# Edge gather: one tile of selected batches moved from the GpSimd indirect gathers to row DMAs issued by ScalarE, with one held batch fewer

A Trainium2 kernel in raw Bass, reviewed for correctness before it was run.

## The reference

~~~python
import numpy as np
import jax
import jax.numpy as jnp
def _softmax(x, axis=-1):
    return jax.nn.softmax(x, axis=axis)
def _gelu(x):
    return jax.nn.gelu(x, approximate=True)
def _silu(x):
    return jax.nn.silu(x)
def _sigmoid(x):
    return jax.nn.sigmoid(x)
def _layernorm(x, axis=-1, eps=1e-05):
    m = jnp.mean(x, axis=axis, keepdims=True)
    v = jnp.var(x, axis=axis, keepdims=True)
    return (x - m) / jnp.sqrt(v + eps)
def _scatter_add(tgt, idx, src, axis=0):
    return tgt.at[idx].add(src)
def _segment_sum(src, seg, n):
    return jax.ops.segment_sum(src, seg, n)
kernel_name = 'mk_gnn_resnorm_d1_gnn_r8_b42399'
def setup_inputs(seed: int=0):
    np.random.seed(seed)
    _w = jnp.asarray
    def _rec_inputs():
        import jax
        import jax.numpy as jnp
        _gk = jax.random.key(seed)
        x = -0.000202 + 1 * jax.random.normal(jax.random.fold_in(_gk, 1), (12500, 128), jnp.float32)
        _s = jax.random.randint(jax.random.fold_in(_gk, 2), (200000,), 0, 12500, jnp.int32)
        _d = jax.random.randint(jax.random.fold_in(_gk, 3), (200000,), 0, 12500, jnp.int32)
        _loop = jnp.arange(12500, dtype=jnp.int32)
        src = jnp.concatenate([_s, _d, _loop])
        dst = jnp.concatenate([_d, _s, _loop])
        _o = jnp.argsort(dst, stable=True)
        src = src[_o]
        dst = dst[_o]
        return (x, src, dst)
    x, src, dst = _rec_inputs()
    def _L0_gnn_setup():
        import jax, jax.numpy as jnp
        import numpy as np
        N_NODES = 6250
        N_EDGES = 100000
        IN_FEAT = 128
        OUT_FEAT = 128
        key = jax.random.key(seed)
        ks = jax.random.split(key, 9)
        s = 1.0 / np.sqrt(IN_FEAT)
        return {'x': jax.random.normal(ks[0], (N_NODES, IN_FEAT), dtype=jnp.float32), 'src': jax.random.randint(ks[1], (N_EDGES,), 0, N_NODES), 'dst': jax.random.randint(ks[2], (N_EDGES,), 0, N_NODES), 'W1': jax.random.uniform(ks[3], (IN_FEAT, OUT_FEAT), jnp.float32, -s, s), 'b1': jax.random.uniform(ks[4], (OUT_FEAT,), jnp.float32, -s, s), 'W2': jax.random.uniform(ks[5], (OUT_FEAT, 1), jnp.float32, -s, s), 'b2': jax.random.uniform(ks[6], (1,), jnp.float32, -s, s), 'W4': jax.random.uniform(ks[7], (IN_FEAT, OUT_FEAT), jnp.float32, -s, s), 'b4': jax.random.uniform(ks[8], (OUT_FEAT,), jnp.float32, -s, s)}
    _L0_gnn_all = _L0_gnn_setup()
    _L0_gnn_in = {k: v for k, v in _L0_gnn_all.items() if k in ('W1', 'b1', 'W2', 'b2', 'W4', 'b4')}
    del _L0_gnn_all
    return {'x': x, 'src': src, 'dst': dst, 'L0_gnn_W1': _L0_gnn_in['W1'], 'L0_gnn_b1': _L0_gnn_in['b1'], 'L0_gnn_W2': _L0_gnn_in['W2'], 'L0_gnn_b2': _L0_gnn_in['b2'], 'L0_gnn_W4': _L0_gnn_in['W4'], 'L0_gnn_b4': _L0_gnn_in['b4']}
def reference(x, src, dst, L0_gnn_W1, L0_gnn_b1, L0_gnn_W2, L0_gnn_b2, L0_gnn_W4, L0_gnn_b4):
    import jax
    import jax.numpy as jnp
    def _L0_gnn_ref(x, src, dst, W1, b1, W2, b2, W4, b4):
        import jax, jax.numpy as jnp
        import numpy as np
        N_NODES = 6250
        N_EDGES = 100000
        IN_FEAT = 128
        OUT_FEAT = 128
        n_nodes = x.shape[0]
        theta = x[dst] - x[src]
        w = jax.nn.sigmoid(jax.nn.relu(theta @ W1 + b1) @ W2 + b2)
        w_theta = w * theta
        agg = jax.ops.segment_sum(w_theta, dst, num_segments=n_nodes)
        indeg = jax.ops.segment_sum(jnp.ones((dst.shape[0], 1), x.dtype), dst, num_segments=n_nodes)
        return agg + indeg * (x @ W4 + b4)
    x = _layernorm(x + _L0_gnn_ref(x, src, dst, L0_gnn_W1, L0_gnn_b1, L0_gnn_W2, L0_gnn_b2, L0_gnn_W4, L0_gnn_b4), axis=-1)
    return x
_drawn_inputs = setup_inputs
def setup_inputs(seed=0):
    import zlib
    import numpy as np
    out = dict(_drawn_inputs(seed))
    spreads = {}
    factors = {'L0_gnn_b1': 26.638}
    for name, (base, spread) in spreads.items():
        noise = np.random.default_rng([zlib.crc32(name.encode()), seed]).standard_normal(out[name].shape)
        drawn = base * np.exp(spread * noise) if base else spread * noise
        out[name] = jnp.asarray(drawn.astype(out[name].dtype))
    for name, factor in factors.items():
        out[name] = (out[name] * factor).astype(out[name].dtype)
    return out
~~~

## The kernel before

This version passed the check below.

Parts that the change does not touch are left out, as marked.

~~~python
import concourse.bass as bass
from concourse import mybir
from contextlib import ExitStack
FP32 = mybir.dt.float32
BF16 = mybir.dt.bfloat16
I32 = mybir.dt.int32
ALU = mybir.AluOpType
ACT = mybir.ActivationFunctionType
AX = mybir.AxisListType
P = 128
F = 128
EPS = 1e-5
ROUND = 12582912.0
BT = 7
NB = 4
K = BT * NB
CHUNK = K * P
BATCH = BT * P
NEAR = 42
WK = 3 * NEAR
SW = F + 2
RB = 6
SB = 3
SLOTS = 4
DB = 2
HELD = 21
EARLY = 3
PACE = {10: 12, 13: 18, 16: 24}
PAIRS = (BT + 1) // 2
STEPS = 4
GT = 4
COLS = 8
BANKS = 6
STAGES = 4
GU = 4
ZR = 10
class Sizes:
    def __init__(self, nodes, edges):
        self.nodes, self.edges = nodes, edges
        self.chunks = edges // CHUNK
        self.batches = self.chunks * NB
        left = edges - self.chunks * CHUNK
        assert 0 < left <= BATCH
        self.left = left
        self.full_tiles = edges // P
        self.last_rows = edges - self.full_tiles * P
        assert 0 < self.last_rows < P
        self.tiles = self.full_tiles + 1
        self.tail_tiles = self.tiles - self.chunks * K
        self.last_base = nodes - P
        self.gp = max(n for n in range(1, P) if edges % (n * GU) == 0 and nodes % (n * GU) == 0)
        self.edge_turns = edges // (self.gp * GU)
        self.node_tiles = nodes // self.gp
        self.tp = max(n for n in range(1, P + 1) if nodes % (n * GT) == 0)
        self.each = nodes // self.tp
        self.groups = self.each // GT
        self.held = [(h + 1) * self.batches // (HELD + 1) for h in range(HELD)]
        assert min(b - a for a, b in zip([0] + self.held, self.held)) > PAIRS * STEPS and self.groups > 16
class Chain:
    def __init__(self, eng, sem, before):
        self.eng, self.sem, self.count = eng, sem, before
    def __call__(self, ins):
        ins.then_inc(self.sem, 1)
        self.count = self.count + 1
        self.eng.wait_ge(self.sem, self.count)
def wait(eng, sem, value):
    if value > 0:
        eng.wait_ge(sem, value)
def build(nc, x, src, dst, W1, b1, W2, b2, W4, b4, x_cols, x_turned, src_tiles, dst_tiles, firsts, out):
    z = Sizes(x.shape[0], src.shape[0])
    with ExitStack() as ctx:
        def sb(name, shape, dt=FP32):
            return ctx.enter_context(nc.sbuf_tensor(name, shape, dt))
        def ps(name, shape, dt=FP32):
            return ctx.enter_context(nc.psum_tensor(name, shape, dt))
        def sem(name):
            return ctx.enter_context(nc.semaphore(name))
        def sems(name, n):
            return [sem(f"{name}{i}") for i in range(n)]
        acc = nc.dram_tensor("acc", (z.nodes + P, F + 1), FP32, kind="Internal").ap()
        table = nc.dram_tensor("table", (z.nodes, 2 * F), FP32, kind="Internal").ap()
        parts_of = nc.dram_tensor("parts_of", (SLOTS, 3 * P, F), BF16, kind="Internal").ap()
# ... lines 83 to 95 left out
        before = sb("before", [P, P])
        src_at = sb("src_at", [P, z.tiles], I32)
        rel = sb("rel", [P, z.tiles], BF16)
        near_row = sb("near_row", [P, z.batches + 1], I32)
        neg_ids = sb("neg_ids", [P, z.batches + 1])
        base_i = sb("base_i", [P, z.chunks], I32)
        base_f = sb("base_f", [P, z.chunks])
        step = sb("step", [P, z.chunks])
        extremes = sb("extremes", [P, 8])
        wrong = sb("wrong", [P, 12])
        bad = sb("bad", [P, 1])
        arena = sb("arena", [P, RB * BT * 2 * F])
        gath = arena[:, :].rearrange("p (t f) -> p t f", f=2 * F)
        held_x = sb("held_x", [P, HELD * BT, F])
        held_u = sb("held_u", [P, BT, F])
        held_xT = sb("held_xT", [P, 2, P])
        dst_rows = sb("dst_rows", [P, 2, DB * BATCH], I32)
        parts = sb("parts", [P, 2 * NB, F], BF16)
        away = sb("away", [P, 2, BATCH], BF16)
        hot_ne = sb("hot_ne", [P, 2, BATCH], BF16)
        hot_en = sb("hot_en", [P, SB, BT, P])
        diff = sb("diff", [P, BT, F])
        logit = sb("logit", [P, 2, BT])
        scaled_x = sb("scaled_x", [P, SB, BT, SW])
        window = sb("window", [P, 3, F])
        winT = sb("winT", [P, 2, P])
# ... lines 122 to 133 left out
        neg_half = sb("neg_half", [P, 1])
        bits = sb("bits", [P, 1], I32)
        square = sb("square", [P, 1])
        rstd = sb("rstd", [P, 1])
        yout = sb("yout", [P, 2, F])
        spare_row = sb("spare_row", [P, 1])
        flag_f = sb("flag_f", [P, 1])
        flag = sb("flag", [P, 1], I32)
        taken = [0]
        def in_arena(n):
# ... lines 144 to 182 left out
        ps_base = ps_log[:, 2 * P:2 * P + z.chunks]
        ps_near = ps_win[:, 0:z.batches + 1]
        ps_group = [ps_z[0][:, 0:GT, :], ps_z[0][:, GT:2 * GT, :], ps_z[1][:, 0:GT, :], ps_z[1][:, GT:2 * GT, :]] + [
            bank[:, :].rearrange("p (t f) -> p t f", f=F) for bank in (ps_hid, ps_sum)]
        ps_rel = [ps_z[n][:, 0:GT, :].rearrange("p t f -> p (t f)") for n in range(2)]
        def ps_wgt(g):
            lo = (g % 2) * BT
            return ps_log[:, lo:lo + tiles_of(g)]
        const_in = sem("const_in")
        w_in = sem("w_in")
        iota_done = sem("iota_done")
        const_chain = sem("const_chain")
        const_done = sem("const_done")
        src_in = sems("src_in", EARLY + 1)
        dst_in = sem("dst_in")
        first_in = sem("first_in")
        base_chain = sem("base_chain")
        base_ready = sem("base_ready")
        rel_ready = sem("rel_ready")
        group_in = sems("group_in", COLS)
        turned = sem("turned")
        turn_copied = sem("turn_copied")
        table_out = sems("table_out", STAGES)
        window_in = sems("window_in", 3)
        win_ready = sem("win_ready")
        own_ready = sem("own_ready")
        win_read = sem("win_read")
        high_ready = sem("high_ready")
        rest_ready = sem("rest_ready")
        mid_ready = sem("mid_ready")
        low_ready = sem("low_ready")
        parts_out = sems("parts_out", 2)
        parts_in = sems("parts_in", 2 * NB)
        rows_of_dst_in = sems("rows_of_dst_in", 2)
        held_in = sem("held_in")
        heldT_ready = sem("heldT_ready")
        heldT_copied = sem("heldT_copied")
        held_u_ready = sem("held_u_ready")
        held_u_copied = sem("held_u_copied")
        x_copied = sem("x_copied")
        gathered = sems("gathered", RB)
        away_ready = sem("away_ready")
        hot_ready = sem("hot_ready")
        z_ready = sem("z_ready")
        z_read = sem("z_read")
        relu_ready = sem("relu_ready")
        logit_ready = sem("logit_ready")
        wgt_ready = sem("wgt_ready")
        wgt_col_ready = sem("wgt_col_ready")
        hot_en_ready = sem("hot_en_ready")
        scaled = sem("scaled")
        summed = sem("summed")
        sums_out = sem("sums_out")
# ... lines 236 to 239 left out
        y_ready = sem("y_ready")
        y_out = sems("y_out", 2)
        judge_chain = sem("judge_chain")
        judged = sem("judged")
# ... lines 244 to 246 left out
        sp_gate = sem("sp_gate")
        act_gate = sem("act_gate")
        pool_gate = sem("pool_gate")
        dve_gate = sem("dve_gate")
        g_clear = sem("g_clear")
        g_cleared = sem("g_cleared")
        g_tile = sem("g_tile")
        g_ids_in = sems("g_ids_in", GU)
        g_x_in = sems("g_x_in", GU)
        g_added = sems("g_added", GU)
        g_node_in = sems("g_node_in", GU)
        g_node_out = sems("g_node_out", GU)
        (g_theta_ready, g_thetaT_ready, g_thetaT_copied, g_hid_ready, g_relu_ready, g_logit_ready,
         g_wgt_ready, g_terms_ready, g_dst_ready, g_spread, g_same_ready, g_to_ready, g_sum_ready,
# ... lines 261 to 266 left out
        last_chunk = z.chunks - 1
        all_batches = z.batches + 1
        first_tiles = RB * BT
        def chunk_of(g):
            return min(g // NB, last_chunk)
        def chunk_and_place(g):
            return chunk_of(g), g - chunk_of(g) * NB
        def end_of(c):
            return all_batches if c == last_chunk else (c + 1) * NB
        def tiles_of(g):
            return z.tail_tiles if g == z.batches else BT
        held_no = {g: h for h, g in enumerate(z.held)}
        ringed = [g for g in range(all_batches) if g not in held_no]
        place = {g: n for n, g in enumerate(ringed)}
        def slot_of(g):
            return (place[g] % RB) * BT
        def landed(g):
            return 16 * (BT * (place[g] // RB) + tiles_of(g))
        def held_step(g):
            for h, at in enumerate(z.held):
                n = g - (z.held[h - 1] + 1 if h else 0)
                if g < at:
                    return (h, n // STEPS, n % STEPS) if 0 <= n < PAIRS * STEPS else None
            return None
        def pair(q):
            return range(2 * q, min(BT, 2 * q + 2))
        def wait_for_table(eng):
            for s in range(STAGES):
                eng.wait_ge(table_out[s], 16 * len(range(s, z.groups, STAGES)))
            eng.wait_ge(x_copied, 16 * z.groups)
        def by_chunk(a, k):
            return a[:, 0:z.chunks * k].rearrange("p (c k) -> p c k", k=k)
        def by_batch(a):
            return a[:, 0:z.chunks * K].rearrange("p (c k) -> p c k", k=BT)
        def spread_over(a, n, k):
            return a[:, 0:n].rearrange("p (c a) -> p c a", a=1).to_broadcast([P, n, k])
        def place_bases(dve):
            v = nc.vector
            link = Chain(dve, base_chain, 0)
            dve.wait_ge(first_in, 16)
            n, c = z.batches, z.chunks
            link(v.tensor_scalar(base_i[:, :], by_chunk(first_i, NB)[:, :, 0], z.last_base, None, ALU.min))
            v.tensor_tensor(by_chunk(near_off, NB), by_chunk(first_i, NB), spread_over(base_i, c, NB), ALU.subtract)
            link(v.tensor_tensor(near_off[:, n:n + 1], first_i[:, n:n + 1], base_i[:, c - 1:c], ALU.subtract))
            link(v.tensor_scalar(near_off[:, :], near_off[:, :], 0.0, float(P - NEAR), ALU.max, ALU.min))
            link(v.tensor_scalar(near_row[:, :], near_off[:, :], 3.0, None, ALU.mult))
            v.tensor_copy(base_f[:, :], base_i[:, :]).then_inc(base_ready, 1)
            dve.wait_ge(base_ready, 1)
            v.tensor_tensor(by_chunk(neg_ids, NB), by_chunk(near_off, NB), spread_over(base_f, c, NB), ALU.add)
            link(v.tensor_tensor(neg_ids[:, n:n + 1], near_off[:, n:n + 1], base_f[:, c - 1:c], ALU.add))
            v.tensor_scalar(neg_ids[:, :], neg_ids[:, :], node_no[:, :], -1.0, ALU.add, ALU.mult).then_inc(base_ready, 1)
            v.tensor_copy(ps_base, base_f[:, :]).then_inc(base_ready, 1)
            v.tensor_copy(ps_near, near_off[:, :]).then_inc(base_ready, 1)
            link(v.tensor_tensor(step[:, 1:c], base_f[:, 0:c - 1], base_f[:, 1:c], ALU.subtract))
        def place_rel(dve):
            v = nc.vector
# ... lines 323 to 332 left out
        def load_group(sp, k):
            s = k % COLS
            sp.dma_start(group_cols[:, s, :, :], x_turned[:, k * GT:(k + 1) * GT, :]).then_inc(group_in[s], 16)
        def copy_x(sp, k):
            each = z.nodes // z.groups
            sp.dma_start(table[k * each:(k + 1) * each, F:2 * F], x[k * each:(k + 1) * each, :]).then_inc(x_copied, 16)
        def project_group(pe, k):
            s, bank = k % COLS, ps_group[k % BANKS]
# ... lines 341 to 346 left out
        def copy_group(act, k):
# ... lines 348 to 352 left out
            act.wait_ge(turn_copied, k + 1)
            act.dma_start(in_table(table, k)[:, :, 0:F], group_u[0:z.tp, s, :, :]).then_inc(table_out[s], 16)
        def turn_held(pe, h, q):
            pe.wait_ge(held_in, 16 * BT * HELD)
            wait(pe, held_u_copied, h * PAIRS + q)
            for t, e in enumerate(pair(q)):
# ... lines 359 to 372 left out
        def copy_held(act, h, q):
            n = len(pair(q))
            act.wait_ge(held_u_ready, h * PAIRS + q + 1)
            if h:
                act.wait_ge(z_read, z.held[h - 1] + 1)
            nc.scalar.copy(held_u[:, 2 * q:2 * q + n, :],
                           ps_hid[:, 2 * P:(2 + n) * P].rearrange("p (t f) -> p t f", f=F)).then_inc(held_u_copied, 1)
# ... lines 380 to 384 left out
        def store_parts(sp, c):
# ... lines 386 to 394 left out
            sp.wait_ge(parts_out[c % 2], 16 * (c // 2 + 1))
            sp.sem_inc(sp_gate, 1)
            for g in range(c * NB, end_of(c)):
                load_parts(sp, g)
        def load_window(sp, c):
            base = sp.value_load(base_i[0:1, c:c + 1], min_val=0, max_val=z.last_base)
            sp.dma_start(winT[:, c % 2, :], x_cols[:, bass.ds(base, P)]).then_inc(window_in[c % 3], 16)
            sp.dma_start(window[:, c % 3, :], x[bass.ds(base, P), :]).then_inc(window_in[c % 3], 16)
        def store_result(sp, c):
            sp.wait_ge(y_ready, c + 1)
            if c:
                sp.wait_ge(y_out[(c - 1) % 2], 16 * ((c - 1) // 2 + 1))
            sp.sem_inc(sp_gate, 1)
            base = sp.value_load(base_i[0:1, c:c + 1], min_val=0, max_val=z.last_base)
            sp.dma_start(out[bass.ds(base, P), :], yout[:, c % 2, :]).then_inc(y_out[c % 2], 16)
        def load_src(sp, lo, hi, to):
            sp.dma_start(src_at[:, lo:hi], src_tiles[:, lo:hi]).then_inc(to, 16)
        def windows_sync(sp):
            for h in range(EARLY):
                load_src(sp, z.held[h] * BT, z.held[h] * BT + BT, src_in[h])
            sp.dma_start(first_i[:, :], firsts.rearrange("(a b) -> a b", a=1).to_broadcast([P, all_batches]))\
                .then_inc(first_in, 16)
            for to, what in ((w14[:, 0:F], W1), (w14[:, F:2 * F], W4)):
                sp.dma_start(to, what).then_inc(w_in, 16)
            for k in range(COLS):
                load_group(sp, k)
            for h in range(EARLY + 1):
                lo = z.held[h - 1] * BT + BT if h else 0
                load_src(sp, lo, z.held[h] * BT if h < EARLY else z.tiles, src_in[EARLY])
            for to, what in ((w2[:, :], W2),
                             (b1_rows[:, :], b1.rearrange("(a o) -> a o", a=1).to_broadcast([P, F])),
                             (b4_rows[:, :], b4.rearrange("(a o) -> a o", a=1).to_broadcast([P, F])),
                             (w2_rows[:, :], W2.rearrange("f a -> a f").to_broadcast([P, F])),
                             (b1_col[:, :], b1.rearrange("(p a) -> p a", a=1)),
                             (b2_col[:, :], b2.rearrange("(a o) -> a o", a=1).to_broadcast([P, 1]))):
                sp.dma_start(to, what).then_inc(const_in, 16)
            sp.dma_start(dst_at[:, :], dst_tiles).then_inc(dst_in, 16)
            sp.wait_ge(base_ready, 1)
            sp.sem_inc(sp_gate, 1)
            for c in range(2):
                load_window(sp, c)
            for k in range(z.groups):
                copy_x(sp, k)
                if k + COLS < z.groups:
                    sp.wait_ge(turned, k + 1)
                    sp.sem_inc(sp_gate, 1)
                    load_group(sp, k + COLS)
            store_parts(sp, 0)
            for c in range(last_chunk + 1):
                if c < last_chunk:
# ... lines 445 to 448 left out
            for q in range(2):
                sp.wait_ge(y_out[q], 16 * len(range(q, last_chunk + 1, 2)))
            sp.sem_inc(sp_gate, 1)
        def windows_gpsimd(pool):
            for h, g in enumerate(z.held):
                if h <= EARLY:
                    pool.wait_ge(src_in[h], 16 if h < EARLY else 16 * (EARLY + 1))
                    pool.sem_inc(pool_gate, 1)
                if h in PACE:
                    pool.wait_ge(turned, PACE[h])
                    pool.sem_inc(pool_gate, 1)
                for t in range(BT):
                    ids = bass.IndirectOffsetOnAxis(ap=src_at[:, g * BT + t:g * BT + t + 1], axis=0)
                    nc.gpsimd.indirect_dma_start(held_x[:, h * BT + t, :], None, x, ids).then_inc(held_in, 16)
            wait_for_table(pool)
            pool.wait_ge(judged, 1)
            pool.sem_inc(pool_gate, 1)
            for n, g in enumerate(ringed):
                if n >= RB:
                    pool.wait_ge(scaled, ringed[n - RB] + 1)
                    pool.sem_inc(pool_gate, 1)
                if n >= 2:
                    pool.wait_ge(z_ready, ringed[n - 2] + 1)
                for t in range(tiles_of(g)):
                    ids = bass.IndirectOffsetOnAxis(ap=src_at[:, g * BT + t:g * BT + t + 1], axis=0)
                    nc.gpsimd.indirect_dma_start(gath[:, slot_of(g) + t, :], None, table, ids)\
                        .then_inc(gathered[place[g] % RB], 16)
        def windows_tensor(pe):
            def own_side(g):
                b, buf = g % 2, g % (2 * NB)
                wait(pe, relu_ready, g - 1)
                pe.wait_ge(parts_in[buf], 16 * (g // (2 * NB) + 1))
                pe.wait_ge(hot_ready, g + 1)
                for t in range(tiles_of(g)):
                    last = nc.tensor.matmul(ps_z[b][:, t, :], hot_ne[0:WK, b, t * P:(t + 1) * P],
                                            parts[0:WK, buf, :], start=True, stop=True)
                last.then_inc(z_ready, 1)
            def carry(c):
                pe.wait_ge(carry_ready, c)
                pe.wait_ge(sums_out, c)
                nc.tensor.matmul(ps_sum[:, 0:SW], carry_sel[:, c % 2, :], sums[:, :], start=True, stop=False)
            def add_up(g):
                b = g % SB
                stop = g + 1 == end_of(chunk_of(g))
                pe.wait_ge(hot_en_ready, g + 1)
                pe.wait_ge(scaled, g + 1)
                pe.wait_ge(wgt_col_ready, g + 1)
                for t in range(tiles_of(g)):
                    last = nc.tensor.matmul(ps_sum[:, 0:SW], hot_en[:, b, t, :], scaled_x[:, b, t, :],
                                            start=(g == 0 and t == 0), stop=(stop and t == tiles_of(g) - 1))
                last.then_inc(summed, 1)
            def project_window(c):
                pe.wait_ge(window_in[c % 3], 32 * (c // 3 + 1))
                wait(pe, win_read, c)
                nc.tensor.matmul(ps_win[:, 0:2 * F], winT[:, c % 2, :], w14[:, :], start=True, stop=True)\
                    .then_inc(win_ready, 1)
            pe.wait_ge(w_in, 16 * 2)
# ... lines 506 to 530 left out
        def windows_scalar(act):
            def load_dst_rows(p):
                lo, hi = p * DB * BATCH, min(z.edges, (p + 1) * DB * BATCH)
                nc.scalar.dma_start(dst_rows[0:WK, p % 2, 0:hi - lo],
                                    dst[lo:hi].rearrange("(a e) -> a e", a=1).to_broadcast([WK, hi - lo]))\
                    .then_inc(rows_of_dst_in[p % 2], 16)
            def distance(g):
                b, p, lo = g % 2, g // DB, g % DB * BATCH
                n = tiles_of(g) * P if g < z.batches else z.left
                wait(act, hot_ready, g - 1)
                act.wait_ge(rows_of_dst_in[p % 2], 16 * (p // 2 + 1))
                nc.scalar.activation(away[0:WK, b, 0:n], dst_rows[0:WK, p % 2, lo:lo + n], ACT.Abs,
                                     bias=neg_ids[0:WK, g:g + 1]).then_inc(away_ready, 1)
            def one_hot(g):
                b = g % 2
                n = tiles_of(g) * P if g < z.batches else z.left
                wait(act, z_ready, g - 1)
                act.wait_ge(away_ready, g + 1)
                nc.scalar.activation(hot_ne[0:WK, b, 0:n], away[0:WK, b, 0:n], ACT.Relu, bias=ones_col[0:WK, :],
                                     scale=-1.0).then_inc(hot_ready, 1)
            def gate(g):
                b, n = g % 2, tiles_of(g)
                wait(act, summed, g + 1 - SB)
                act.wait_ge(logit_ready, g + 1)
                nc.scalar.activation(ps_wgt(g), logit[:, b, 0:n], ACT.Sigmoid, bias=b2_col[:, :])\
                    .then_inc(wgt_ready, 1)
                nc.scalar.activation(scaled_x[:, g % SB, 0:n, F], logit[:, b, 0:n], ACT.Sigmoid, bias=b2_col[:, :])\
                    .then_inc(wgt_col_ready, 1)
            def high(c):
                act.wait_ge(own_ready, c + 1)
                wait(act, parts_out[c % 2], 16 * (c // 2))
                nc.scalar.copy(stage[:, c % 2, 0, :], own[:, :]).then_inc(high_ready, 1)
            def mid(c):
                act.wait_ge(rest_ready, c + 1)
                nc.scalar.copy(stage[:, c % 2, 1, :], rest[:, :]).then_inc(mid_ready, 1)
            for p in range(2):
                load_dst_rows(p)
            for k in range(z.groups):
                copy_group(act, k)
                if k == z.groups // 2 + 3:
                    high(0)
                if k == z.groups // 2 + 6:
                    mid(0)
            act.wait_ge(const_in, 16 * 6)
            act.wait_ge(base_ready, 2)
            for g in range(3):
                distance(g)
                one_hot(g)
            load_dst_rows(2)
            for g in range(all_batches):
                c, j = chunk_and_place(g)
                if j == 1 and c < last_chunk:
                    mid(c + 1)
                gate(g)
                if j == 0 and c < last_chunk:
                    high(c + 1)
                if g + 3 < all_batches:
                    distance(g + 3)
                    one_hot(g + 3)
                if g % DB == 0 and g + 3 + DB < all_batches:
                    load_dst_rows((g + 2) // DB + 2)
                if held_step(g):
                    h, q, step_no = held_step(g)
                    if step_no == 1:
                        copy_heldT(act, h, q)
                    if step_no == 3:
                        copy_held(act, h, q)
        def inverse_root(link):
            v = nc.vector
            link(v.tensor_scalar(var[:, :], mv[:, 1:2], EPS, None, ALU.add))
            v.tensor_scalar(neg_half[:, :], var[:, :], -0.5, None, ALU.mult)
            link(v.tensor_scalar(bits[:, :], var[:, :].bitcast(I32), 1, None, ALU.logical_shift_right))
            link(v.tensor_scalar(rstd[:, :].bitcast(I32), bits[:, :], -1.0, float(0x5F3759DF), ALU.mult, ALU.add))
            for _ in range(3):
                link(v.scalar_tensor_tensor(square[:, :], rstd[:, :], rstd[:, :], neg_half[:, :],
                                            ALU.mult, ALU.mult))
                link(v.scalar_tensor_tensor(rstd[:, :], square[:, :], 1.5, rstd[:, :], ALU.add, ALU.mult))
        ROWS, NORM = 4, 9
        def windows_vector(dve):
            v = nc.vector
            def difference(g):
                b, n = g % 2, tiles_of(g)
                dve.wait_ge(z_ready, g + 1)
                if g in held_no:
                    dve.wait_ge(held_u_copied, (held_no[g] + 1) * PAIRS)
                    u = held_u[:, 0:n, :]
                else:
                    dve.wait_ge(gathered[place[g] % RB], landed(g))
                    u = gath[:, slot_of(g):slot_of(g) + n, 0:F]
                v.tensor_tensor(ps_z[b][:, 0:n, :], ps_z[b][:, 0:n, :], u, ALU.subtract).then_inc(z_read, 1)
                dve.wait_ge(z_read, g + 1)
            def weigh(g):
                b, n = g % 2, tiles_of(g)
                wait(dve, logit_ready, g)
                v.scalar_tensor_tensor(diff[:, 0:n, :], ps_z[b][:, 0:n, :], 0.0,
                                       w2_rows[:, :].rearrange("p (a f) -> p a f", a=1).to_broadcast([P, n, F]),
                                       ALU.max, ALU.mult).then_inc(relu_ready, 1)
            def add_logit(g):
                b, n = g % 2, tiles_of(g)
                wait(dve, wgt_col_ready, g - 1)
                dve.wait_ge(relu_ready, g + 1)
                v.tensor_reduce(logit[:, b, 0:n], diff[:, 0:n, :], AX.X, ALU.add).then_inc(logit_ready, 1)
            def one_hot_rows(g):
                b, n, lo = g % SB, tiles_of(g), g * BT
                wait(dve, summed, g + 1 - SB)
                v.tensor_tensor(hot_en[:, b, 0:n, :],
                                ps_col.rearrange("p (a n) -> p a n", a=1).to_broadcast([P, n, P]),
                                rel[:, lo:lo + n].rearrange("p (t a) -> p t a", a=1).to_broadcast([P, n, P]),
                                ALU.is_equal).then_inc(hot_en_ready, 1)
            def scale_rows(g):
                b, n = g % 2, tiles_of(g)
                rows = held_x[:, held_no[g] * BT:held_no[g] * BT + n, :] if g in held_no else \
                    gath[:, slot_of(g):slot_of(g) + n, F:2 * F]
                dve.wait_ge(wgt_ready, g + 1)
                v.tensor_tensor(scaled_x[:, g % SB, 0:n, 0:F], rows,
                                ps_wgt(g).rearrange("p (t a) -> p t a", a=1).to_broadcast([P, n, F]), ALU.mult)\
                    .then_inc(scaled, 1)
            def take_sums(c):
                dve.wait_ge(summed, end_of(c))
                v.tensor_copy(sums[:, :], ps_sum[:, 0:SW]).then_inc(sums_out, 1)
            def take_window(c):
                dve.wait_ge(win_ready, c + 1)
                wait(dve, low_ready, c)
                v.tensor_tensor(own[:, :], ps_win[:, 0:F], b1_rows[:, :], ALU.add).then_inc(own_ready, 1)
                wait(dve, rows_done, c - 2)
                v.tensor_tensor(lin[:, c % 3, :], ps_win[:, F:2 * F], b4_rows[:, :], ALU.add).then_inc(win_read, 1)
            def take_high(c):
                dve.wait_ge(high_ready, c + 1)
                v.tensor_tensor(rest[:, :], own[:, :], stage[:, c % 2, 0, :], ALU.subtract).then_inc(rest_ready, 1)
            def low(c):
                dve.wait_ge(mid_ready, c + 1)
                v.tensor_tensor(stage[:, c % 2, 2, :], rest[:, :], stage[:, c % 2, 1, :], ALU.subtract)\
                    .then_inc(low_ready, 1)
            def select_carry(c):
                v.tensor_scalar(carry_sel[:, c % 2, :], col_minus_row[:, :], step[:, c:c + 1], None,
                                ALU.is_equal).then_inc(carry_ready, 1)
            def finish_rows(c):
                link = Chain(dve, rows_chain, c * ROWS)
                dve.wait_ge(sums_out, c + 1)
                dve.wait_ge(win_read, c + 1)
                link(v.tensor_scalar(sw1[:, :], sums[:, F:F + 1], 1.0, None, ALU.add))
                link(v.scalar_tensor_tensor(mix[:, :], window[:, c % 3, :], sw1[:, :],
                                            sums[:, 0:F], ALU.mult, ALU.subtract))
                v.scalar_tensor_tensor(y[:, :], lin[:, c % 3, :], sums[:, F + 1:F + 2],
                                       mix[:, :], ALU.mult, ALU.add).then_inc(rows_done, 1)
                dve.wait_ge(rows_done, c + 1)
                link(v.bn_stats(stats[:, :], y[:, :]))
                dve.sem_inc(dve_gate, 1)
                link(v.bn_aggr(mv[:, :], stats[:, :]))
            def normalise(c):
# ... lines 681 to 684 left out
                v.scalar_tensor_tensor(yout[:, c % 2, :], y[:, :], mv[:, 0:1], rstd[:, :].to_broadcast([P, F]),
                                       ALU.subtract, ALU.mult).then_inc(y_ready, 1)
            def judge(piece):
                lo, full, n = z.chunks * K, z.full_tiles, z.last_rows
# ... lines 689 to 749 left out
        JUDGE = (0, 2, 3, 4)
        def constants_gpsimd(pool):
            nc.gpsimd.iota(col_minus_row[:, :], [[1, P]], base=0, channel_multiplier=-1,
                           allow_small_or_imprecise_dtypes=True).then_inc(iota_done, 1)
            nc.gpsimd.iota(row_no[:, :], [[0, 1]], base=0, channel_multiplier=1,
                           allow_small_or_imprecise_dtypes=True).then_inc(iota_done, 1)
        def constants_vector(dve):
            v = nc.vector
# ... lines 758 to 767 left out
            v.memset(hot_ne[:, :, :], 0.0)
            v.tensor_scalar(spare_row[:, :], row_no[:, :], float(z.nodes), None, ALU.add).then_inc(const_done, 1)
            dve.wait_ge(const_done, 1)
        def check_tensor(pe):
# ... lines 772 to 788 left out
        def general_sync(sp):
# ... lines 790 to 793 left out
            for n in range(per // ZR):
                w = ZR * (F + 1)
                sp.dma_start(flat[:, n * w:(n + 1) * w], g_zero[0:G, :]).then_inc(g_cleared, 16)
            sp.dma_start(acc[z.nodes:z.nodes + P, :], g_zero[:, 0:F + 1]).then_inc(g_cleared, 16)
            sp.wait_ge(g_cleared, 16 * (per // ZR + 1))
            sp.sem_inc(g_tile, 1)
# ... lines 800 to 805 left out
            def node(n, i, u):
                sp.dma_start(g_acc[0:G, :], acc[bass.ds(n * G, G), :]).then_inc(g_node_in[u], 16)
                sp.dma_start(g_x[0:G, :], x[bass.ds(n * G, G), :]).then_inc(g_node_in[u], 16)
                sp.wait_ge(g_y_ready, n + 1)
                sp.dma_start(out[bass.ds(n * G, G), :], yout[0:G, 0, :]).then_inc(g_node_out[u], 16)
                sp.wait_ge(g_node_out[u], 16 * (i + 1))
                sp.sem_inc(sp_gate, 1)
# ... lines 813 to 831 left out
        def general_tensor(pe):
            def edge(t, i, u):
# ... lines 834 to 837 left out
                nc.tensor.matmul(ps_rel[0][0:G, 0:G], g_dst_f[0:G, :].to_broadcast([G, G]), ident[0:G, 0:G],
                                 start=True, stop=True).then_inc(g_spread, 1)
                pe.wait_ge(g_thetaT_copied, t + 1)
                nc.tensor.matmul(ps_hid[:, 0:G], w14[:, 0:F], g_thetaT[:, 0:G], start=True, stop=True)\
# ... lines 842 to 847 left out
                nc.tensor.matmul(ps_sum[0:G, 0:F + 1], g_same[0:G, 0:G], g_terms[0:G, :],
                                 start=True, stop=True).then_inc(g_sum_ready, 1)
            def node(n, i, u):
                pe.wait_ge(g_node_in[u], 32 * (i + 1))
# ... lines 852 to 872 left out
        def general_vector(dve):
            EDGE, NODE = 4, 14
# ... lines 875 to 902 left out
            def node(n, i, u):
# ... lines 904 to 914 left out
                v.tensor_scalar(yout[0:G, 0, :], y[0:G, :], mv[0:G, 0:1], rstd[0:G, :],
                                ALU.subtract, ALU.mult).then_inc(g_y_ready, 1)
            edge_tiles(dve, edge)
            node_tiles(dve, node)
# ... lines 919 to 946 left out
            windows_vector(dve)
            unless_placed(dve, general_vector)
_INS = ["x", "src", "dst", "L0_gnn_W1", "L0_gnn_b1", "L0_gnn_W2", "L0_gnn_b2", "L0_gnn_W4", "L0_gnn_b4"]
def lay_out(inputs):
    import numpy as _np
    arrays = {f"in_{name}": _np.ascontiguousarray(inputs[name]) for name in _INS}
    x, src, dst = arrays["in_x"], arrays["in_src"], arrays["in_dst"]
    z = Sizes(x.shape[0], src.shape[0])
    spare = z.tiles * P - z.edges
    arrays["in_x_cols"] = _np.ascontiguousarray(x.T)
    arrays["in_x_turned"] = _np.ascontiguousarray(x.reshape(z.tp, z.each, F).transpose(2, 1, 0))
    arrays["in_src_tiles"] = _np.ascontiguousarray(_np.pad(src, (0, spare)).reshape(z.tiles, P).T)
    arrays["in_dst_tiles"] = _np.ascontiguousarray(
        _np.pad(dst, (0, spare), constant_values=-1).reshape(z.tiles, P).T)
    arrays["in_firsts"] = _np.ascontiguousarray(dst[0::BATCH])
    return arrays
def kernel(**inputs):
    import concourse.bacc as _bacc
    from concourse import mybir as _mybir
    from concourse.bass_utils import run_bass_kernel_spmd as _run
    nc = _bacc.Bacc("TRN2", target_bir_lowering=False, num_devices=1)
    arrays = lay_out(inputs)
    args = [nc.dram_tensor(name, a.shape, _mybir.dt.from_np(a.dtype), kind="ExternalInput").ap()
            for name, a in arrays.items()]
    out = nc.dram_tensor("out", arrays["in_x"].shape, _mybir.dt.float32, kind="ExternalOutput").ap()
    build(nc, *args, out)
    r = _run(nc, [arrays], core_ids=[0])
    return r.results[0]["out"]
~~~

## The change

The change takes work off the GpSimd gather queue. For 28 chosen batches the seventh tile is no longer gathered indirectly. Instead the ScalarE queue reads that tile's source ids into registers and copies single rows of `table` into a double-buffered `helped` tile, a few rows per batch over the preceding `FILL` batches. VectorE then subtracts and scales that tile separately, and one held batch is given up to pay for the SBUF.

~~~diff
--- before.py
+++ after.py
@@ -22,17 +22,19 @@
 RB = 6
 SB = 3
 SLOTS = 4
 DB = 2
-HELD = 21
+HELD = 20
 EARLY = 3
 PACE = {10: 12, 13: 18, 16: 24}
 PAIRS = (BT + 1) // 2
 STEPS = 4
 GT = 4
 COLS = 8
 BANKS = 6
 STAGES = 4
+ROWS = 8
+FILL = P // ROWS
 GU = 4
 ZR = 10
 class Sizes:
     def __init__(self, nodes, edges):
@@ -55,8 +57,11 @@
         self.each = nodes // self.tp
         self.groups = self.each // GT
         self.held = [(h + 1) * self.batches // (HELD + 1) for h in range(HELD)]
         assert min(b - a for a, b in zip([0] + self.held, self.held)) > PAIRS * STEPS and self.groups > 16
+        ends = [FILL * (k + 1) for k in range((self.batches - 2) // FILL)]
+        self.helped = [min(g for g in range(e, e + 3) if g > e and g not in self.held) for e in ends]
+        self.helped = [g for g in self.helped if g < self.batches]
 class Chain:
     def __init__(self, eng, sem, before):
         self.eng, self.sem, self.count = eng, sem, before
     def __call__(self, ins):
@@ -65,9 +70,9 @@
         self.eng.wait_ge(self.sem, self.count)
 def wait(eng, sem, value):
     if value > 0:
         eng.wait_ge(sem, value)
-def build(nc, x, src, dst, W1, b1, W2, b2, W4, b4, x_cols, x_turned, src_tiles, dst_tiles, firsts, out):
+def build(nc, x, src, dst, W1, b1, W2, b2, W4, b4, x_cols, x_turned, src_tiles, src_helped, dst_tiles, firsts, out):
     z = Sizes(x.shape[0], src.shape[0])
     with ExitStack() as ctx:
         def sb(name, shape, dt=FP32):
             return ctx.enter_context(nc.sbuf_tensor(name, shape, dt))
@@ -105,8 +110,10 @@
         wrong = sb("wrong", [P, 12])
         bad = sb("bad", [P, 1])
         arena = sb("arena", [P, RB * BT * 2 * F])
         gath = arena[:, :].rearrange("p (t f) -> p t f", f=2 * F)
+        helped_at = sb("helped_at", [P, P], I32)
+        helped = sb("helped", [P, 2, 2 * F])
         held_x = sb("held_x", [P, HELD * BT, F])
         held_u = sb("held_u", [P, BT, F])
         held_xT = sb("held_xT", [P, 2, P])
         dst_rows = sb("dst_rows", [P, 2, DB * BATCH], I32)
@@ -214,8 +221,12 @@
         parts_out = sems("parts_out", 2)
         parts_in = sems("parts_in", 2 * NB)
         rows_of_dst_in = sems("rows_of_dst_in", 2)
         held_in = sem("held_in")
+        helped_at_in = sem("helped_at_in")
+        helped_in = sems("helped_in", 2)
+        diff_begun = sem("diff_begun")
+        scale_begun = sem("scale_begun")
         heldT_ready = sem("heldT_ready")
         heldT_copied = sem("heldT_copied")
         held_u_ready = sem("held_u_ready")
         held_u_copied = sem("held_u_copied")
@@ -275,14 +286,17 @@
             return all_batches if c == last_chunk else (c + 1) * NB
         def tiles_of(g):
             return z.tail_tiles if g == z.batches else BT
         held_no = {g: h for h, g in enumerate(z.held)}
+        helped_no = {g: h for h, g in enumerate(z.helped)}
         ringed = [g for g in range(all_batches) if g not in held_no]
         place = {g: n for n, g in enumerate(ringed)}
         def slot_of(g):
             return (place[g] % RB) * BT
+        def ring_tiles(g):
+            return tiles_of(g) - 1 if g in helped_no else tiles_of(g)
         def landed(g):
-            return 16 * (BT * (place[g] // RB) + tiles_of(g))
+            return 16 * sum(ring_tiles(f) for f in ringed[place[g] % RB:place[g] + 1:RB])
         def held_step(g):
             for h, at in enumerate(z.held):
                 n = g - (z.held[h - 1] + 1 if h else 0)
                 if g < at:
@@ -428,8 +442,9 @@
                              (b1_col[:, :], b1.rearrange("(p a) -> p a", a=1)),
                              (b2_col[:, :], b2.rearrange("(a o) -> a o", a=1).to_broadcast([P, 1]))):
                 sp.dma_start(to, what).then_inc(const_in, 16)
             sp.dma_start(dst_at[:, :], dst_tiles).then_inc(dst_in, 16)
+            sp.dma_start(helped_at[0:len(z.helped), :], src_helped).then_inc(helped_at_in, 16)
             sp.wait_ge(base_ready, 1)
             sp.sem_inc(sp_gate, 1)
             for c in range(2):
                 load_window(sp, c)
@@ -468,9 +483,9 @@
                     pool.wait_ge(scaled, ringed[n - RB] + 1)
                     pool.sem_inc(pool_gate, 1)
                 if n >= 2:
                     pool.wait_ge(z_ready, ringed[n - 2] + 1)
-                for t in range(tiles_of(g)):
+                for t in range(ring_tiles(g)):
                     ids = bass.IndirectOffsetOnAxis(ap=src_at[:, g * BT + t:g * BT + t + 1], axis=0)
                     nc.gpsimd.indirect_dma_start(gath[:, slot_of(g) + t, :], None, table, ids)\
                         .then_inc(gathered[place[g] % RB], 16)
         def windows_tensor(pe):
@@ -562,8 +577,25 @@
                 nc.scalar.copy(stage[:, c % 2, 0, :], own[:, :]).then_inc(high_ready, 1)
             def mid(c):
                 act.wait_ge(rest_ready, c + 1)
                 nc.scalar.copy(stage[:, c % 2, 1, :], rest[:, :]).then_inc(mid_ready, 1)
+            def fill(g):
+                h, n = g // FILL, g % FILL
+                if h >= len(z.helped):
+                    return
+                if g == 0:
+                    act.wait_ge(helped_at_in, 16)
+                    wait_for_table(act)
+                    act.sem_inc(act_gate, 1)
+                if n == 0 and h >= 2:
+                    act.wait_ge(scaled, z.helped[h - 2] + 1)
+                    act.sem_inc(act_gate, 1)
+                rows = [act.alloc_register(f"row{g}_{r}") for r in range(ROWS)]
+                act.load(rows, helped_at[h:h + 1, n * ROWS:(n + 1) * ROWS])
+                for r, row in enumerate(rows):
+                    at = act.snap(row, donate=True).with_bounds(min_val=0, max_val=z.nodes - 1)
+                    p = n * ROWS + r
+                    act.dma_start(helped[p:p + 1, h % 2, :], table[bass.ds(at, 1), :]).then_inc(helped_in[h % 2], 16)
             for p in range(2):
                 load_dst_rows(p)
             for k in range(z.groups):
                 copy_group(act, k)
@@ -588,8 +620,9 @@
                     distance(g + 3)
                     one_hot(g + 3)
                 if g % DB == 0 and g + 3 + DB < all_batches:
                     load_dst_rows((g + 2) // DB + 2)
+                fill(g)
                 if held_step(g):
                     h, q, step_no = held_step(g)
                     if step_no == 1:
                         copy_heldT(act, h, q)
@@ -615,9 +648,16 @@
                     dve.wait_ge(held_u_copied, (held_no[g] + 1) * PAIRS)
                     u = held_u[:, 0:n, :]
                 else:
                     dve.wait_ge(gathered[place[g] % RB], landed(g))
+                    n = ring_tiles(g)
                     u = gath[:, slot_of(g):slot_of(g) + n, 0:F]
+                if g in helped_no:
+                    h = helped_no[g]
+                    dve.wait_ge(helped_in[h % 2], 16 * P * (h // 2 + 1))
+                    v.tensor_tensor(ps_z[b][:, n, :], ps_z[b][:, n, :], helped[:, h % 2, 0:F], ALU.subtract)\
+                        .then_inc(diff_begun, 1)
+                    dve.wait_ge(diff_begun, h + 1)
                 v.tensor_tensor(ps_z[b][:, 0:n, :], ps_z[b][:, 0:n, :], u, ALU.subtract).then_inc(z_read, 1)
                 dve.wait_ge(z_read, g + 1)
             def weigh(g):
                 b, n = g % 2, tiles_of(g)
@@ -638,13 +678,18 @@
                                 rel[:, lo:lo + n].rearrange("p (t a) -> p t a", a=1).to_broadcast([P, n, P]),
                                 ALU.is_equal).then_inc(hot_en_ready, 1)
             def scale_rows(g):
                 b, n = g % 2, tiles_of(g)
+                dve.wait_ge(wgt_ready, g + 1)
+                if g in helped_no:
+                    h, n = helped_no[g], n - 1
+                    v.tensor_scalar(scaled_x[:, g % SB, n, 0:F], helped[:, h % 2, F:2 * F], ps_wgt(g)[:, n:n + 1], None,
+                                    ALU.mult).then_inc(scale_begun, 1)
+                    dve.wait_ge(scale_begun, h + 1)
                 rows = held_x[:, held_no[g] * BT:held_no[g] * BT + n, :] if g in held_no else \
                     gath[:, slot_of(g):slot_of(g) + n, F:2 * F]
-                dve.wait_ge(wgt_ready, g + 1)
                 v.tensor_tensor(scaled_x[:, g % SB, 0:n, 0:F], rows,
-                                ps_wgt(g).rearrange("p (t a) -> p t a", a=1).to_broadcast([P, n, F]), ALU.mult)\
+                                ps_wgt(g)[:, 0:n].rearrange("p (t a) -> p t a", a=1).to_broadcast([P, n, F]), ALU.mult)\
                     .then_inc(scaled, 1)
             def take_sums(c):
                 dve.wait_ge(summed, end_of(c))
                 v.tensor_copy(sums[:, :], ps_sum[:, 0:SW]).then_inc(sums_out, 1)
@@ -955,8 +1000,10 @@
     spare = z.tiles * P - z.edges
     arrays["in_x_cols"] = _np.ascontiguousarray(x.T)
     arrays["in_x_turned"] = _np.ascontiguousarray(x.reshape(z.tp, z.each, F).transpose(2, 1, 0))
     arrays["in_src_tiles"] = _np.ascontiguousarray(_np.pad(src, (0, spare)).reshape(z.tiles, P).T)
+    last_tiles = [g * BT + BT - 1 for g in z.helped]
+    arrays["in_src_helped"] = _np.ascontiguousarray(arrays["in_src_tiles"].T[last_tiles])
     arrays["in_dst_tiles"] = _np.ascontiguousarray(
         _np.pad(dst, (0, spare), constant_values=-1).reshape(z.tiles, P).T)
     arrays["in_firsts"] = _np.ascontiguousarray(dst[0::BATCH])
     return arrays
~~~

## The check

The check is the build for the chip, then a run in the instruction-level simulator with its race detector on. The run must end, and the outputs must be finite and agree with the reference within bounds. The ways it can end:

A. it passes
B. a data race: two accesses to the same memory (SBUF, PSUM or DRAM) that nothing orders, a PSUM bank conflict among them
C. a semaphore race: a wait that different increments can meet, or an increment or clear that is not ordered with a wait and can change what the wait sees
D. deadlock or hang: instructions wait on each other for ever, whether the build finds the cycle, the simulator stops, or the run times out
E. NaN or inf turns up in an output or on the way
F. wrong values: finite, but they differ from the reference by more than the check allows
G. a read of memory that was never written or still holds another tile's data, or an access out of bounds
H. the build refuses the kernel: no space, an operand or instruction that the hardware rules do not allow, or a check of the builder such as low-precision accumulation
I. the chip stops the program with an error

## The review, before the run

Sizes first. There are 412500 edges and 12500 nodes, so `chunks` = 115, `batches` = 460, `tail_tiles` = 3 and `tiles` = 3223. With `HELD` = 20 the held batches are 21, 43, 65, … 438. The smallest gap is 21, above `PAIRS * STEPS` = 16. `helped` is 17, 33, 49, 66 (65 is held), 81, … 449, which is 28 entries, all below 460.

**Fill count against its wait (least trust).** The module defines `ROWS = 8` and `FILL = P // ROWS`, so `FILL` = 16. `build` already contains `ROWS, NORM = 4, 9`, indented beside `def windows_vector(dve):`, and the diff leaves it there. That makes `ROWS` a local of `build`. `fill` is nested in `windows_scalar` inside `build`, so its `ROWS` is that closure variable, 4, while `FILL` is still the module's 16.

Each `fill(g)` therefore allocates four registers, loads `helped_at[h:h + 1, n * ROWS:(n + 1) * ROWS]` with four ids, and issues four DMAs. Over n = 0..15, `p = n * ROWS + r` covers partitions 0..63 only. A completed DMA adds 16, so one helped tile adds 64 × 16 = 1024 to `helped_in[h % 2]`.

VectorE waits `dve.wait_ge(helped_in[h % 2], 16 * P * (h // 2 + 1))`. For h = 0 that is 2048. The next increments to `helped_in[0]` come from h = 2, whose fill begins at g = 32. ScalarE cannot get there: `gate(17)` waits `logit_ready` 18, which needs `difference(17)`, where VectorE is stopped. `fill(32)` also waits `scaled` ≥ 18, which needs the same batch. GpSimd then stops on `scaled`/`z_ready`, the tensor engine on `relu_ready`, and SP on `y_ready`. Nothing else increments `helped_in`. Partitions 64..127 of `helped` are never written either, but the read lies behind the wait that is never met.

**Name resolution.** `windows_scalar` is defined before `ROWS, NORM = 4, 9`. The engine bodies are called at the end of `build`, where `windows_vector(dve)` is, so the name is bound to 4 and raises no error. `Sizes` uses only the global `FILL`.

**`gathered` counts.** `landed` now sums `ring_tiles(f)` over the batches in the same ring slot. This matches the `for t in range(ring_tiles(g))` issue loop. Safe.

**`table` reads by ScalarE.** `fill(0)` calls `wait_for_table(act)` after `gate(0)`, which already depends on gathers from the finished table. Ordered, with no cycle.

**Reuse of `helped`.** Slot `h % 2` is refilled only after `act.wait_ge(scaled, z.helped[h - 2] + 1)`. `scaled` follows `scale_begun` on VectorE, so both readers have finished. Safe.

**VectorE split.** `difference` writes tile 6 first and waits `diff_begun`, then writes tiles 0..5 with `z_read`. The split in `scale_rows` has the same shape. `diff_begun` and `scale_begun` rise once per helped batch, in order. No two instructions overlap.

**Inputs.** The `lay_out` order `src_tiles, src_helped, dst_tiles, firsts` matches the signature. `src_helped` is 28 × 128 and lands in `helped_at[0:28, :]` under `helped_at_in`, which `fill(0)` waits for. `last_tiles` selects tile `g * 7 + 6`, the tile left out of the ring.

**Space.** Dropping a held batch frees 3584 bytes per partition. `helped_at` and `helped` take 512 + 2048. It fits. Five semaphores are added.

**Build risk.** The new register calls (`alloc_register`, list `load`, `snap(row, donate=True)`) are forms not seen in the earlier version. Four are live at a time, and the row index is bounded to 0..12499.

**Numerics.** Tile 6 gets the same subtraction and multiplication as before, so values would be unchanged if the rows arrived.

Chances: A 3%, B 1%, C 1%, D 90%, E 0.5%, F 0.5%, G 1%, H 2.5%, I 0.5%.

Forecast: D

## The result

The version deadlocked.

~~~text
DeadlockException: Deadlock detected!
simulate(): machine quiescent with 13 timeline(s) still parked — deadlock:
  core 0 I-13219: parked on SemWait { wait: SyncWait { sync_type: semaphore, id: 169, ant_name: Some("z_ready"), wait_mode: sem_ge_imm, wait_value: Some(20), wait_reg: None }, receive_overhead_ns: 8 }
  core 0 I-23851: parked on DeviceAcquire { device: Engine { engine: PE, component: WAIT_STAGE }, role: OTHER, parts: DeviceParts { mask: 65535, mode: 0 } }
  core 0 I-23851: parked on SemWait { wait: SyncWait { sync_type: semaphore, id: 178, ant_name: Some("sums_out"), wait_mode: sem_ge_imm, wait_value: Some(4), wait_reg: None }, receive_overhead_ns: 29 }
  core 0 I-23854: parked on DeviceAcquire { device: Engine { engine: PE, component: WAIT_STAGE }, role: OTHER, parts: DeviceParts { mask: 65535, mode: 0 } }
  core 0 I-34733: parked on SemWait { wait: SyncWait { sync_type: semaphore, id: 172, ant_name: Some("logit_ready"), wait_mode: sem_ge_imm, wait_value: Some(18), wait_reg: None }, receive_overhead_ns: 8 }
  core 0 I-34734: parked on DeviceAcquire { device: Engine { engine: Activation, component: WAIT_STAGE }, role: OTHER, parts: DeviceParts { mask: 65535, mode: 0 } }
  core 0 I-34736: parked on DeviceAcquire { device: Engine { engine: Activation, component: WAIT_STAGE }, role: OTHER, parts: DeviceParts { mask: 65535, mode: 0 } }
  core 0 I-50011: parked on SemWait { wait: SyncWait { sync_type: semaphore, id: 152, ant_name: Some("helped_in0"), wait_mode: sem_ge_imm, wait_value: Some(2048), wait_reg: None }, receive_overhead_ns: 7 }
  core 0 I-50013: parked on DeviceAcquire { device: Engine { engine: DVE, component: WAIT_STAGE }, role: OTHER, parts: DeviceParts { mask: 65535, mode: 0 } }
  core 0 I-50015: parked on DeviceAcquire { device: Engine { engine: DVE, component: WAIT_STAGE }, role: OTHER, parts: DeviceParts { mask: 65535, mode: 0 } }
  core 0 I-649: parked on SemWait { wait: SyncWait { sync_type: semaphore, id: 137, ant_name: Some("low_ready"), wait_mode: sem_ge_imm, wait_value: Some(6), wait_reg: None }, receive_overhead_ns: 0 }
  Core 0: DVE waits for ACT, ACT waits for DVE.
  The program has branches, so an instruction said to be still to come may never run.
  Core 0: DVE is stuck at I-50011 (TensorTensor, kernel.py:657): helped_in0 (Sem152) is 1024 and must be >= 2048. ACT I-35254 (DMACopy, kernel.py:597) would add 16, but comes 278 instructions after I-34733, where ACT is stuck; 831 more instructions would add to it.
[cut]
~~~

## The repair

A later version passed the same check. Against the failing version:

~~~diff
--- before.py
+++ after.py
@@ -26,20 +26,20 @@
 HELD = 20
 EARLY = 3
 PACE = {10: 12, 13: 18, 16: 24}
 PAIRS = (BT + 1) // 2
 STEPS = 4
 GT = 4
 COLS = 8
 BANKS = 6
 STAGES = 4
-ROWS = 8
-FILL = P // ROWS
+FETCH = 8
+FILL = P // FETCH
 GU = 4
 ZR = 10
 class Sizes:
     def __init__(self, nodes, edges):
         self.nodes, self.edges = nodes, edges
         self.chunks = edges // CHUNK
         self.batches = self.chunks * NB
         left = edges - self.chunks * CHUNK
         assert 0 < left <= BATCH
@@ -583,23 +583,23 @@
                 if h >= len(z.helped):
                     return
                 if g == 0:
                     act.wait_ge(helped_at_in, 16)
                     wait_for_table(act)
                     act.sem_inc(act_gate, 1)
                 if n == 0 and h >= 2:
                     act.wait_ge(scaled, z.helped[h - 2] + 1)
                     act.sem_inc(act_gate, 1)
-                rows = [act.alloc_register(f"row{g}_{r}") for r in range(ROWS)]
-                act.load(rows, helped_at[h:h + 1, n * ROWS:(n + 1) * ROWS])
+                rows = [act.alloc_register(f"row{g}_{r}") for r in range(FETCH)]
+                act.load(rows, helped_at[h:h + 1, n * FETCH:(n + 1) * FETCH])
                 for r, row in enumerate(rows):
                     at = act.snap(row, donate=True).with_bounds(min_val=0, max_val=z.nodes - 1)
-                    p = n * ROWS + r
+                    p = n * FETCH + r
                     act.dma_start(helped[p:p + 1, h % 2, :], table[bass.ds(at, 1), :]).then_inc(helped_in[h % 2], 16)
             for p in range(2):
                 load_dst_rows(p)
             for k in range(z.groups):
                 copy_group(act, k)
                 if k == z.groups // 2 + 3:
                     high(0)
                 if k == z.groups // 2 + 6:
                     mid(0)
~~~

## Which parts matter

Each of these was run through the same check:

- only the part of the repair at lines 35 to 36 (from `ROWS = 8`) of the failing version: deadlocked, as before

## Why

**The fault.** The change adds `ROWS = 8` and `FILL = P // ROWS` at module level and uses both names in `fill`. `build` already holds `ROWS, NORM = 4, 9`, just above `def windows_vector(dve):`, and the diff leaves that line alone. `fill` sits in `windows_scalar`, inside `build`, so its `ROWS` is the local one. The name is looked up when `fill` runs, and by then it is 4. `FILL` was computed from the module value and stays 16.

A helped tile is thus spread over 16 calls of `fill`, but each call issues four row DMAs instead of eight. Partitions `p = n * ROWS + r` run from 0 to 63. The 64 DMAs add 64 × 16 = 1024 to `helped_in[h % 2]`. The reader asks for `16 * P * (h // 2 + 1)`, which is 2048 for h = 0.

**Order of events.** The first entry of `z.helped` is 17.

- ScalarE's order is `fill(0)` to `fill(15)`, which serve h = 0 and raise `helped_in0`. Then comes `fill(16)`, which serves h = 1 and raises `helped_in1`. Then comes `gate(17)` in trip 17. The next call that raises `helped_in0` is `fill(32)`, for h = 2, in trip 32.
- VectorE's order is the wait on `helped_in0` in `difference(17)`, ahead of the `add_logit(17)` that raises `logit_ready` to 18.

VectorE waits for 2048 and holds 1024. ScalarE stands at `gate(17)`, `act.wait_ge(logit_ready, g + 1)`, which is 18. VectorE would supply that only after its own wait. `fill(32)` lies behind `gate(17)`, and it also waits for `scaled` ≥ 18, which needs batch 17.

The tool says the same: "helped_in0 (Sem152) is 1024 and must be >= 2048", and ScalarE is parked on `logit_ready` at 18.

A second number confirms four rows per call. The tool counts one DMACopy plus "831 more instructions" that would still add to `helped_in0`. There are 28 helped batches, so 14 have even h. Thirteen tiles remain after h = 0, and 13 × 64 = 832. With eight rows per call it would be 13 × 128 = 1664.

The other parked waits follow. `z_ready` at 20 matches GpSimd's wait before the gathers of batch 22. `sums_out` at 4 matches `carry(4)` on the tensor engine. `low_ready` at 6 also needs VectorE to move on, though the line that waits there is not shown.

**The repair.** It renames the constant to `FETCH` in the module and in the three uses in `fill`: the register list, the slice of `helped_at`, and `p`. No local `FETCH` appears in the code shown, so `fill` reads 8. It then issues 8 × 16 = 128 DMAs per tile, fills all 128 partitions and reaches 2048. This cures the fault: the wait is unchanged and the missing rows arrive.

The run of the module lines alone decides which part cures. With no module `ROWS` left, `fill` still ran and deadlocked as before, so it was reading the local one. The uses in `fill` make the difference. The module line is needed only so that `FETCH` exists; the uses without it were not run.

Two other ways out would be wrong by the code (both not run). Lowering the wait to 1024 would let VectorE read `helped` partitions 64 to 127, which nothing writes. Setting the local `ROWS` to 8 would break `Chain(dve, rows_chain, c * ROWS)`, because `finish_rows` makes exactly four linked steps.

The rest of the change, such as `landed`, the split in `difference` and `scale_rows`, and the reuse of `helped`, has no part in the fault. The later version that passed keeps it. The evidence does not show what the change did to run time.

## On a chip

By the code, a chip would hang as well: half of the row DMAs that the first wait counts on are never issued, and the next ones on that semaphore lie behind the wait, so the VectorE wait cannot be met. The Trainium skill page "Debugging Trainium Hangs" lists an unsatisfiable set of semaphore waits as a cause of hangs at kernel level. No run on a chip is shown.

## The review in hindsight

The review named both cause and letter. The deciding step was to ask which `ROWS` the nested function sees: "That makes `ROWS` a local of `build`." It then carried the two values apart, 4 in `fill` and 16 in `FILL`, to 1024 against 2048. The tool printed these same numbers, along with the `logit_ready` ≥ 18 the review named for `gate(17)`.

It also closed the way out by checking that the next increments come from `fill(32)`, behind `gate(17)`. That turns a late increment into one that never comes.

One detail is off. The review says that "the tensor engine on `relu_ready`, and SP on `y_ready`" would stop. The printed lines show the tensor engine on `sums_out` at 4, and `low_ready` at 6 among the other parked waits. The lines that set the order of the waits on the tensor engine and SP are left out of the printed code, so the review could not check those two stops. `carry(c)` waits for `sums_out`, which `take_sums(3)` had yet to raise. This does not touch the forecast.

## What to carry to other kernels

When a change adds a module-level name, search the enclosing functions for an assignment to the same name. A nested function takes the enclosing local even when it is assigned further down, while a constant derived at module level keeps the module value. Where one side counts by the loop bound and the other waits for a figure derived elsewhere, multiply both out: here a count of 16 × 4 × 16 = 1024 stood against a wait for 2048.
